# A change to a kernel

A Trainium2 kernel in raw Bass for eight cores. Each change is traced through the code before it is run; then its result is given, and at the end why.

## The inputs

From the reference program:

~~~python
kernel_name = 'mk_prb_d1_jaxref_r8_a3f553'
~~~

The reference program's inputs, by name, type and shape, before any split over the cores:

~~~text
L0_attn_hidden_states: float32 [2, 2048, 128]
L0_attn_Wqkv: float32 [128, 384]
L0_attn_bqkv: float32 [384]
L0_attn_Wout: float32 [128, 128]
L0_attn_bout: float32 [128]
L0_ffn_Wqkv: float32 [6, 128, 3072]
L0_ffn_q_scale: float32 [6, 64]
L0_ffn_k_scale: float32 [6, 64]
L0_ffn_Wo: float32 [6, 1024, 128]
L0_ffn_ln_g: float32 [6, 128]
L0_ffn_ln_b: float32 [6, 128]
L0_ffn_W1: float32 [6, 128, 682]
L0_ffn_b1: float32 [6, 682]
L0_ffn_W2: float32 [6, 341, 128]
L0_ffn_b2: float32 [6, 128]
~~~

## The kernel

This version passes the check below. Parts that the changes do not touch are left out, as marked.

~~~python
import math
from collections import namedtuple
from contextlib import ExitStack
import numpy as np
import concourse.bass as bass
from concourse import mybir
P = 128
BATCH, SEQ, D = 2, 2048, 128
DEPTH, HEADS, DH = 6, 16, 64
INNER = HEADS * DH
WIN = 32
WINS = P // WIN
HALF = DH // 2
QK_SCALE = 8.0
FF = int(D * 4 * 2 / 3)
FK = 3
FROWS = [P, P, FF - 2 * P]
NH, NDH, NM = 16, 8, 64
NL = SEQ // NM
PINV_ITERS = 6
PAIRS = NH // 2
EPS = 1e-5
CORES = 8
PER_BATCH = CORES // BATCH
REACH = 2 + WIN
SLAB_TILES = 5
SLAB = SLAB_TILES * P
HALO_TILES = 1
LOCAL = HALO_TILES + SLAB_TILES
OWN = -(-(SEQ - SLAB) // (PER_BATCH - 1))
assert OWN + REACH * (DEPTH - 1) <= SLAB
ENDS = [min(SLAB + i * OWN, SEQ) for i in range(PER_BATCH)]
# ... lines 33 to 36 left out
UH = HEADS // 2
# ... lines 38 to 44 left out
C_IDENT = C_ROT + 4 * LOCAL * DH
# ... lines 46 to 53 left out
TILES = [(layer, t) for layer in range(DEPTH) for t in range(0 if layer == 0 else HALO_TILES, LOCAL)]
FIRST = [TILES.index((layer, 0 if layer == 0 else HALO_TILES)) for layer in range(DEPTH)]
N_TILES = len(TILES)
N_UNITS = 2 * N_TILES
LAST_LAG = 8
# ... lines 59 to 62 left out
def constants(core):
    first = core % PER_BATCH == 0
    start = ENDS[core % PER_BATCH] - SLAB - HALO_TILES * P
    half = np.arange(0, DH, 2, dtype=np.float32)
# ... lines 67 to 92 left out
def after(eng, sem, n):
    if n >= 0:
        eng.wait_ge(sem, n + 1)
def run_steps(step, n_units, lag, unit, lead=0):
    for s in range(-lead, n_units + lag):
        step(lambda k: unit(s - k) if 0 <= s - k < n_units else None)
def attention_unit(g):
    n = g // 2
    return Unit(g, g % 2, n, n % 2, *TILES[n])
def plain_unit(g):
    return Unit(g, 0, g, g % 2, 0, g)
def final_unit(layer):
    return 2 * (FIRST[layer + 1] if layer + 1 < DEPTH else N_TILES) - 1 if layer >= 0 else -1
def program(nc, hid, slab, a_wqkv, a_bqkv, a_wout, a_bout, wqkv, q_scale, k_scale, wo, ln_g, ln_b, w1, b1, w2, b2,
# ... lines 107 to 109 left out
    ALU, ACT, AX = mybir.AluOpType, mybir.ActivationFunctionType, mybir.AxisListType
    ctx = ExitStack()
    with ctx:
        def sb(name, shape, dt=fp32, scope=ctx):
            return scope.enter_context(nc.sbuf_tensor(name, shape, dt))
        def sem(name):
            return ctx.enter_context(nc.semaphore(name))
        psum = ctx.enter_context(nc.psum_tensor("psum", [P, 8 * 512], fp32))
        bank = [psum[:, i * 512:(i + 1) * 512] for i in range(8)]
        xa = sb("xa", [P, LOCAL * P + 1])
        att = sb("att", [P, SLAB_TILES, D])
        consts = sb("consts", [P, C_MASK])
        rot = consts[:, C_ROT:C_IDENT].rearrange("p (k t d) -> p k t d", k=4, t=LOCAL)
        ident = consts[:, C_IDENT:C_IDENT + P]
        decay = consts[:, C_DECAY:C_DECAY + 1]
        earlier = consts[:, C_EARLIER:C_EARLIER + 1]
# ... lines 126 to 130 left out
        x_in, c_in, m_in, p_in, s_init = sem("x_in"), sem("c_in"), sem("m_in"), sem("p_in"), sem("s_init")
        s_stat, s_ln, s_norm, s_tr, s_put, f_par = (sem(n) for n in ("s_stat", "s_ln", "s_norm", "s_tr", "s_put", "f_par"))
        def rows(h):
            return slice(64 * h, 64 * h + 64)
# ... lines 135 to 157 stand in the diff
                last = nc.gpsimd.tensor_tensor(
                    tab[:, layer % 2, k, :, dst], rot[:, k, :, src * HALF:(src + 1) * HALF],
                    scales[:, k // 2, layer:layer + 1, dst].broadcast_to([P, LOCAL, HALF]), ALU.mult)
# ... lines 161 to 167 stand in the diff
            xq = sb("xq", [P, SLAB], scope=ny)
            xl = sb("xl", [P, NM], scope=ny)
            a_land, a_in = sem("a_land"), sem("a_in")
            aw = sb("aw", [P, 3 * D], scope=ny)
# ... lines 172 to 186 left out
            with ExitStack() as scope:
# ... lines 188 to 192 left out
                GROUPS = [(4 * i, 4) for i in range(CHUNKS)] + [(BT, 4), (BT + 4, LOCAL - 4)]
                BATCHES = [(0, 8), (8, LN_TILES)]
                STATS = 7
                x_first, x_zero, s_newton = sem("x_first"), sem("x_zero"), sem("s_newton")
                with nc.Block() as block:
                    @block.sync
                    def _(sp):
# ... lines 200 to 232 left out
                    def _(pool):
                        nc.gpsimd.memset(xa[64:P, 0:1], 0.0).then_inc(x_zero, 1)
                        pool.wait_ge(x_zero, 1)
                        nc.gpsimd.memset(par[:, :, :], 0.0).then_inc(f_par, 1)
                        for n in range(CHUNKS):
                            after(pool, a_kT, n)
                            c = slice(n * CHUNK, (n + 1) * CHUNK)
                            nc.gpsimd.tensor_tensor(kT_lo[:, c], kT[:, n % 2, :], kT_hi[:, c], ALU.subtract).then_inc(a_klo, 1)
                        pool.wait_ge(a_in, 64)
                        pool.wait_ge(s_init, 3)
                        nc.gpsimd.tensor_tensor(att[:, :, :], att[:, :, :], about[:, :].unsqueeze(1).broadcast_to([P, SLAB_TILES, D]),
                                                ALU.add).then_inc(a_bias, 1)
                    @block.vector
                    def _(dve):
                        mean, var, diff, r, sq = (small[:, k, :] for k in (0, 1, 2, 4, 5))
                        def moments(n):
                            first, end = BATCHES[n]
# ... lines 250 to 263 left out
                        def normalise(n):
                            first, end = BATCHES[n]
# ... lines 266 to 312 left out
                    def _(act):
# ... lines 314 to 320 left out
                        def put(n):
                            first, count = GROUPS[n]
# ... lines 323 to 334 left out
                        def step(at):
                            u = at(0)
                            if u:
                                after(act, a_k_mm, u.g)
                                after(act, a_klo, u.g - 2)
                                nc.scalar.activation(kT[:, u.slot, :], bank[2 + u.slot][:, :], ACT.Identity, bias=ab[:, 1:2])
                                nc.scalar.activation(kT_hi[:, u.n * CHUNK:(u.n + 1) * CHUNK], bank[2 + u.slot][:, :], ACT.Identity,
                                                     bias=ab[:, 1:2]).then_inc(a_kT, 1)
                                after(act, a_v_mm, u.g)
                                after(act, a_vtr, u.g - 2)
                                nc.scalar.activation(vTc[:, u.slot, :], bank[4 + u.slot][:, :], ACT.Identity,
                                                     bias=ab[:, 2:3]).then_inc(a_vT, 1)
                            u = at(1)
                            if u:
                                after(act, a_vtr, u.g)
                                nc.scalar.copy(vt[:, u.n * 4:u.n * 4 + 4, :], bank[6 + u.slot][:, :].rearrange("p (a c) -> p a c", a=4))\
                                    .then_inc(a_v, 1)
# ... lines 352 to 360 left out
                    def _(pe):
                        pe.wait_ge(c_in, 16)
                        def step(at):
                            u = at(0)
                            if u:
                                x = xb[:, u.n * CHUNK:(u.n + 1) * CHUNK]
                                after(pe, s_put, u.n)
                                after(pe, a_kT, u.g - 2)
                                nc.tensor.matmul(bank[2 + u.slot][:, :], aw[:, D:2 * D], x, start=True, stop=True).then_inc(a_k_mm, 1)
                                after(pe, a_vT, u.g - 2)
                                nc.tensor.matmul(bank[4 + u.slot][:, :], aw[:, 2 * D:3 * D], x, start=True, stop=True).then_inc(a_v_mm, 1)
                            u = at(1)
                            if u:
                                after(pe, a_vT, u.g)
                                after(pe, a_v, u.g - 2)
                                for j in range(4):
                                    last = nc.tensor.transpose(bank[6 + u.slot][:, j * P:(j + 1) * P], vTc[:, u.slot, j * P:(j + 1) * P], ident)
                                last.then_inc(a_vtr, 1)
# ... lines 379 to 403 left out
            with ExitStack() as inner:
# ... lines 405 to 411 left out
                pick = sb("pick", [P, 2, 2 * NDH], scope=inner)
                b_s, b_half, b_max, b_e, b_sum, b_rs, b_z, b_tr, b_u, b_zT, b_ztr, b_pick = (
                    sem(n) for n in ("b_s", "b_half", "b_max", "b_e", "b_sum", "b_rs", "b_z", "b_tr", "b_u", "b_zT", "b_ztr", "b_pick"))
                b_pT_act, b_pT_dve = sem("b_pT_act"), sem("b_pT_dve")
                with nc.Block() as block:
                    @block.gpsimd
                    def _(pool):
                        for k, v in enumerate((7.0, 15.0, 13.0)):
                            for h in range(2):
                                last = nc.gpsimd.tensor_scalar(idc[rows(h), k, :], ident[rows(h), rows(h)], v, None, ALU.mult)
                        last.then_inc(c_x, 1)
                    @block.vector
                    def _(dve):
# ... lines 425 to 430 stand in the diff
                            dve.wait_ge(c_x, 1)
                            dve.wait_ge(c_s, 1)
                            nc.vector.tensor_reduce(m2[:, :], s2, AX.X, ALU.max).then_inc(c_x, 1)
# ... lines 434 to 436 left out
                        def landmarks_norm():
                            dve.wait_ge(c_x, 4)
                            nc.vector.tensor_reduce(d2[:, :], e2[:, :, :], AX.X, ALU.add).then_inc(c_x, 1)
# ... lines 440 to 444 left out
                        def step(at):
# ... lines 446 to 486 left out
                    def _(act):
                        def step(at):
# ... lines 489 to 508 left out
                    def _(pe):
# ... lines 510 to 540 left out
                        def step(at):
# ... lines 542 to 574 left out
                        run_steps(step, PAIRS, 2, plain_unit)
            with ExitStack() as inner:
                x2T, viT, kvT, ti = (sb(n, [P, GR, PER, NM], scope=inner) for n in ("x2T", "viT", "kvT", "ti"))
# ... lines 578 to 584 stand in the diff
                    def product(out_bank, left_T, right, g):
                        for j in range(PER):
                            for h in range(2):
                                last = nc.tensor.matmul(out_bank[rows(h), j * NM:(j + 1) * NM], left_T[rows(h), g, j, :],
# ... lines 589 to 591 left out
                    def _(pe):
# ... lines 593 to 598 left out
                        for it in range(PINV_ITERS):
# ... lines 600 to 612 left out
                            for g in range(GR):
                                after(pe, i_t3, n + g)
                                product(bank[2 * g + 1], ti, v, g).then_inc(i_vn, 1)
# ... lines 616 to 620 left out
                        last.then_inc(y_mm_a, 1)
                    @block.sync
                    def _(sp):
                        for i in range(STAGES, PIECES):
# ... lines 625 to 631 stand in the diff
                            nc.gpsimd.tensor_copy(wqkv_hi[:, 0, c], stage[:, i % STAGES, :]).then_inc(w_high, 1)
                            pool.wait_ge(w_high, i + 1)
                            nc.gpsimd.tensor_tensor(wqkv_lo[:, 0, c], stage[:, i % STAGES, :], wqkv_hi[:, 0, c], ALU.subtract).then_inc(w_low, 1)
# ... lines 635 to 640 stand in the diff
                            n = GR * it
                            for k, (ready, done) in enumerate(((i_kv, i_t1), (i_a, i_t2), (i_b, i_t3))):
                                for g in range(GR):
                                    after(dve, ready, n + g)
                                    if k == 0:
                                        after(dve, i_vn, n + g - GR)
# ... lines 647 to 654 stand in the diff
                            after(act, c_xT, g)
                            nc.scalar.copy(x2T[:, g, :, :], lane(2 * g)).then_inc(i_v, 1)
                        for it in range(PINV_ITERS):
                            n = GR * it
                            for g in range(GR):
                                after(act, i_kvt, n + g)
                                nc.scalar.copy(kvT[:, g, :, :], lane(2 * g + 1)).then_inc(i_kvT, 1)
                            for g in range(GR):
                                after(act, i_vn, n + g)
                                nc.scalar.mul(viT[:, g, :, :], lane(2 * g + 1), 0.25).then_inc(i_v, 1)
        with ExitStack() as scope:
            def buf(name, shape, dt=fp32):
                return sb(name, shape, dt, scope)
# ... lines 668 to 672 left out
            rc, rs = (buf(n, [P, 2, 2, UH, 2, HALF]) for n in ("rc", "rs"))
# ... lines 674 to 682 left out
            oT = buf("oT", [P, 2, 2, 4, P])
            stats, mv, ve = buf("stats", [P, 2, 6]), buf("mv", [P, 2, 2]), buf("ve", [P, 2, 1])
            lv, v0, v1, vr = (buf(n, [P, 2, 1]) for n in ("lv", "v0", "v1", "vr"))
            xn = buf("xn", [P, P])
            xnT = buf("xnT", [P, P])
# ... lines 688 to 700 stand in the diff
            q_sq, k_sq, v_raw = sem("q_sq"), sem("k_sq"), sem("v_raw")
            ss_sum, ss_ready, ln_done, r0_ready = (sem(n) for n in ("ss_sum", "ss_ready", "ln_done", "r0_ready"))
            nt_sq, nt_half, r_ready = sem("nt_sq"), sem("nt_half"), sem("r_ready")
            q_used, k_used, rot_q, rot_k = sem("q_used"), sem("k_used"), sem("rot_q"), sem("rot_k")
            qn_ready, kn_ready, qT_mm, kT_mm = sem("qn_ready"), sem("kn_ready"), sem("qT_mm"), sem("kT_mm")
            qb_ready, halo_ready, kb_ready = sem("qb_ready"), sem("halo_ready"), sem("kb_ready")
            s_mm, max_done, sub_done, e_ready = (sem(n) for n in ("s_mm", "max_done", "sub_done", "e_ready"))
            den_done, rden_ready, p_ready = sem("den_done"), sem("rden_ready"), sem("p_ready")
            pT_mm, pT_ready, av_mm, oT_ready = (sem(n) for n in ("pT_mm", "pT_ready", "av_mm", "oT_ready"))
            y_mm, y_used = sem("y_mm"), sem("y_used")
            v2_ready = [sem("v2_ready0"), sem("v2_ready1")]
            v2_tail = sem("v2_tail")
            f1_mm, f1_stat, f1_mv, f1_ve, f1_ln, f1_r0, f1_nt, f1_r = (
                sem(n) for n in ("f1_mm", "f1_stat", "f1_mv", "f1_ve", "f1_ln", "f1_r0", "f1_nt", "f1_r"))
            f2_norm, f2_tr, f2_xT = (sem(n) for n in ("f2_norm", "f2_tr", "f2_xT"))
            f2_gate, f2_val, f2_gelu, f2_h, f2_y, f2_halo, f2_res = (
                sem(n) for n in ("f2_gate", "f2_val", "f2_gelu", "f2_h", "f2_y", "f2_halo", "f2_res"))
            bA, bT, bS, bX, bO, bY, bF = bank[0:2], bank[2], bank[3], bank[4], bank[5], bank[6], bank[7]
            s1 = psum[:, 0:NH * NM].rearrange("p (h m) -> p h m", m=NM)
            def before(n):
# ... lines 721 to 726 stand in the diff
                return u if u and u.half == 0 else None
# ... lines 728 to 741 stand in the diff
                                s = u.g - 2 * FIRST[layer - 1]
                                for i in range(PIECES):
                                    if max(0, 2 * FIRST[layer - 1] + i - 2) == u.g:
                                        load_wqkv(sp, layer, i)
                                if s == 9:
# ... lines 747 to 757 stand in the diff
                            after(sp, v_raw, u.g)
# ... lines 759 to 762 left out
                            for x in range(2):
                                tok, by_win = vtok[:, u.slot, x, :, :, :], v2[x * 64:x * 64 + 2 * WIN, u.slot, :, :, :, :]
                                sp.dma_start(by_win[WIN:2 * WIN, 0, :, :, :], tok[0:WIN, :, :, :]).then_inc(v2_ready[u.slot], 16)
# ... lines 766 to 772 stand in the diff
                    nc.gpsimd.memset(kb[:, :, :, P:P + WIN], 0.0).then_inc(init, 1)
                    def q_normal(u):
# ... lines 775 to 777 left out
                        nc.gpsimd.tensor_tensor(qkn[:, 0, :, :], rc[:, u.half, 0, :, :, :].rearrange("p h f d -> p h (f d)"),
                                                r[:, u.half, 0:UH].unsqueeze(2).broadcast_to([P, UH, DH]), ALU.mult).then_inc(qn_ready, 1)
# ... lines 780 to 813 left out
                    def p_normal(u):
                        after(pool, rden_ready, u.g)
                        nc.gpsimd.tensor_tensor(e[:, u.half, :, :], e[:, u.half, :, :],
                                                rden[:, u.half, :].unsqueeze(2).broadcast_to([P, UH, 2 * WIN]),
                                                ALU.mult).then_inc(p_ready, 1)
                    def own_normal(t):
# ... lines 820 to 826 stand in the diff
                        run(low_and_tables, at(0))
# ... lines 828 to 835 stand in the diff
                        after(act, f2_gate, u.n)
                        after(act, f2_h, u.n - 1)
                        for k in range(FK):
                            last = nc.scalar.activation(ge[0:FROWS[k], k, :], bX[0:FROWS[k], k * P:(k + 1) * P], ACT.Gelu,
# ... lines 840 to 913 left out
                    def v_copy(u):
# ... lines 915 to 917 left out
                            act.wait_ge(v2_ready[u.slot], V2_TILE * (u.n // 2))
# ... lines 919 to 936 stand in the diff
                        run(q_square, at(0))
                        run(exponent, at(2))
                        run(k_square, at(0))
                        run(x_high, first_half(at(-1)))
                        run(q_copy, at(1))
                        run(xn_copy, tile(at(7)))
                        run(p_copy, at(3))
                        run(k_copy, at(1))
                        run(ffn_root, tile(at(6)))
# ... lines 946 to 955 stand in the diff
                    def add_to_stream(source, t, done, scalar, op0):
                        for h in range(2):
                            dst = xa[rows(h), t * P + h:(t + 1) * P + h]
# ... lines 959 to 962 left out
                    nc.vector.tensor_tensor(par_halo[:, :], par[:, 0, B_B2:B_B2 + 1], earlier, ALU.mult).then_inc(f2_halo, 1)
# ... lines 964 to 1009 left out
                    def ffn_add(v):
# ... lines 1011 to 1013 left out
                        if v.n < HALO_TILES:
                            add_to_stream(y2, v.t, f2_halo, earlier, ALU.mult)
                            dve.wait_ge(f2_halo, 2)
                            for h in range(2):
                                dst = xa[rows(h), v.t * P + h:(v.t + 1) * P + h]
# ... lines 1019 to 1034 left out
                    def attention_add(u):
# ... lines 1036 to 1038 left out
                        else:
                            for h in range(2):
                                dst = xa[rows(h), u.t * P + h:(u.t + 1) * P + h]
# ... lines 1042 to 1053 left out
                    def newton(u, f):
# ... lines 1055 to 1063 left out
                        if u:
                            after(dve, nt_sq, u.g)
                            nc.vector.scalar_tensor_tensor(out=r1[:, :], in0=r1[:, :], scalar=-0.5 * R_SCALE ** 2,
                                                           in1=ss[:, h, :], op0=ALU.mult, op1=ALU.mult).then_inc(nt_half, 1)
                        if f:
                            after(dve, f1_nt, 2 * f.n)
                            nc.vector.scalar_tensor_tensor(out=v1[:, i, :], in0=v1[:, i, :], scalar=-0.5, in1=ve[:, i, :], op0=ALU.mult,
                                                           op1=ALU.mult).then_inc(f1_nt, 1)
                        if u:
# ... lines 1073 to 1075 left out
                            nc.vector.scalar_tensor_tensor(out=r[:, h, :], in0=r1[:, :], scalar=1.5, in1=r0[:, h, :],
                                                           op0=ALU.add, op1=ALU.mult).then_inc(r_ready, 1)
                        if f:
# ... lines 1079 to 1091 stand in the diff
                            .then_inc(d_sub, 1)
                    def own_denominators(t):
# ... lines 1094 to 1103 stand in the diff
                        run(ffn_aggregate, tile(at(6)))
                        run(subtract, at(2))
                        run(ffn_normal, tile(at(7)))
                        run(ffn_variance, tile(at(6)))
                        run(ffn_add, tile(at(8)))
                        run(q_rotate, at(0))
                        run(squares, at(0))
                        run(denominators, at(2))
                        run(attention_add, tile(at(5)))
                        run(reciprocals, at(2))
# ... lines 1114 to 1123 stand in the diff
                        c, lb = slice(first + u.half * UW, first + (u.half + 1) * UW), u.layer % 2
# ... lines 1125 to 1134 left out
                    def k_turn(u):
                        after(pe, kn_ready, u.g)
                        after(pe, qb_ready, u.g)
                        for c in range(UP):
                            last = nc.tensor.transpose(bT[:, c * P:(c + 1) * P], qkn[:, 1, 2 * c:2 * c + 2, :].rearrange("p a d -> p (a d)"), ident)
                        last.then_inc(kT_mm, 1)
                    def v_project(u):
# ... lines 1142 to 1148 stand in the diff
                    def scores(u):
# ... lines 1150 to 1153 left out
                        for c in range(UP):
                            for w in range(WINS):
                                i = ((c // 2 * 2 + w // 2) * 2 + c % 2) * 2 * WIN
                                for a in range(2):
                                    at_row = (w % 2 * 2 + a) * WIN
                                    last = nc.tensor.matmul(
                                        bS[at_row:at_row + WIN, i:i + 2 * WIN], qb[rows(a), c, w * WIN:(w + 1) * WIN],
# ... lines 1161 to 1167 stand in the diff
                    def x_turn(u):
                        after(pe, y_used, u.n)
                        after(pe, f2_xT, u.n - 1)
                        nc.tensor.transpose(bF[:, 0:P], xa[:, u.t * P:(u.t + 1) * P], ident).then_inc(f1_mm, 1)
# ... lines 1172 to 1177 left out
                    def q_project(u):
                        if u.half == 0:
                            pe.wait_ge(w_low, pieces_done(u.layer))
                            after(pe, xs_low, u.n)
# ... lines 1182 to 1196 stand in the diff
                            after(pe, f2_gelu, (u.g - 5) // 2)
                        for i in range(4):
                            last = nc.tensor.transpose(bX[:, i * P:(i + 1) * P], e[:, u.half, 2 * i:2 * i + 2, :].rearrange("p a d -> p (a d)"), ident)
                        last.then_inc(pT_mm, 1)
                    def xn_turn(u):
                        after(pe, f2_norm, u.n)
                        nc.tensor.transpose(bF[:, P:2 * P], xn[:, :], ident).then_inc(f2_tr, 1)
                    def q_turn(u):
                        after(pe, qn_ready, u.g)
                        after(pe, kb_ready, u.g - 1)
                        for c in range(UP):
# ... lines 1208 to 1213 stand in the diff
                        pe.wait_ge(v2_tail, V2_TAIL * (u.n + 1))
# ... lines 1215 to 1218 left out
                        for a in range(2):
                            for w in range(WINS):
                                for h in range(2):
                                    last = nc.tensor.matmul(
                                        by_pair[rows(h), a, :, w, :], v2[:, u.slot, w, u.half, a * 2 + h, :],
# ... lines 1224 to 1239 stand in the diff
                        after(pe, d_sub, t - 1)
                        for c in range(2):
# ... lines 1242 to 1267 stand in the diff
                        run(scores, at(2))
                        run(value, tile(at(8)))
                        run(x_turn, tile(at(6)))
                        run(k_project, at(0))
                        run(q_project, at(0))
                        run(ffn_out, tile(at(8)))
                        run(p_turn, at(3))
                        run(xn_turn, tile(at(7)))
# ... lines 1276 to 1307 stand in the diff
    import concourse.bacc as bacc
# ... lines 1309 to 1315 left out
shared["L0_ffn_Wo"].reshape(DEPTH, HEADS // 2, P, D).transpose(0, 2, 1, 3))
    in_maps = []
    for core in range(CORES):
        batch, end = x[core // PER_BATCH], ENDS[core % PER_BATCH]
        start = end - SLAB - HALO_TILES * P
        before = np.zeros((max(-start, 0), D), x.dtype)
# ... lines 1322 to 1330 left out
    for core in range(CORES):
        i = core % PER_BATCH
        own = ENDS[i] - (ENDS[i - 1] if i else 0)
        parts.append(r.results[core]["out_x"][SLAB - own:])
    return np.concatenate(parts).reshape(BATCH, SEQ, D)
~~~

## The check

Each version is built for the chip and then run in the instruction-level simulator with its race detector on. The run must end, and the outputs must be finite and agree with the reference within bounds. A version can fail by a data race, a semaphore race, a deadlock, NaN or inf, wrong values, a read of memory that it has not written, or a refusal by the build. The simulator fills memory that was never written with NaN and refuses most reads of bytes that still belong to an earlier tile.

## Change 1, to the kernel above

~~~diff
--- before.py
+++ after.py
@@ -135,23 +135,23 @@
         stage = sb("stage", [P, STAGES, PIECE])
         wqkv_hi, wqkv_lo = sb("wqkv_hi", [P, 2, 3 * INNER], part), sb("wqkv_lo", [P, 2, 3 * INNER], part)
         w1_sb = sb("w1_sb", [P, 2, 2 * FF])
-        w2_sb = sb("w2_sb", [P, FK, D])
-        wo_sb = sb("wo_sb", [P, HEADS // 2, D])
+        w2_sb = sb("w2_sb", [P, 2, FK, D])
+        wo_sb = sb("wo_sb", [P, 2, HEADS // 2, D])
         tab = sb("tab", [P, 2, 4, LOCAL, DH])
         w_in = [sem(f"w_in{k}") for k in range(STAGES)]
-        wo_in, w1_in, w2_in = sem("wo_in"), sem("w1_in"), sem("w2_in")
+        wo_in, w1_in, w2_in = ([sem(f"{n}{k}") for k in range(2)] for n in ("wo_in", "w1_in", "w2_in"))
         w_high, w_low, f_tab = (sem(n) for n in ("w_high", "w_low", "f_tab"))
         def load_wqkv(sp, layer, i):
             k = (PIECES * layer + i) % STAGES
             after(sp, w_low, PIECES * layer + i - STAGES)
             sp.dma_start(stage[:, k, :], wqkv[layer, :, i * PIECE:(i + 1) * PIECE]).then_inc(w_in[k], 16)
         def load_wo(sp, layer):
-            sp.dma_start(wo_sb[:, :, :], wo[layer, :, :, :]).then_inc(wo_in, 16)
+            sp.dma_start(wo_sb[:, layer % 2, :, :], wo[layer, :, :, :]).then_inc(wo_in[layer % 2], 16)
         def load_w1(sp, layer):
-            sp.dma_start(w1_sb[:, layer % 2, :], w1[layer, :, :]).then_inc(w1_in, 16)
+            sp.dma_start(w1_sb[:, layer % 2, :], w1[layer, :, :]).then_inc(w1_in[layer % 2], 16)
         def load_w2(sp, layer):
-            sp.dma_start(w2_sb[:, 0:2, :], w2[layer, 0:2 * P, :].rearrange("(c p) n -> p c n", p=P)).then_inc(w2_in, 16)
-            sp.dma_start(w2_sb[0:FROWS[2], 2, :], w2[layer, 2 * P:FF, :]).then_inc(w2_in, 16)
+            sp.dma_start(w2_sb[:, layer % 2, 0:2, :], w2[layer, 0:2 * P, :].rearrange("(c p) n -> p c n", p=P)).then_inc(w2_in[layer % 2], 16)
+            sp.dma_start(w2_sb[0:FROWS[2], layer % 2, 2, :], w2[layer, 2 * P:FF, :]).then_inc(w2_in[layer % 2], 16)
         def make_table(layer, k):
             for hf in range(2):
                 dst, src = slice(hf * HALF, (hf + 1) * HALF), (hf + k) % 2
@@ -161,7 +161,10 @@
             last.then_inc(f_tab, 1)
         qTa = sb("qTa", [P, SLAB])
         klb = sb("klb", [P, NH, NM])
-        yp = sb("yp", [P, PAIRS, P + 2 * NDH])
+        yb, yT = sb("yb", [P, P]), sb("yT", [P, P])
+        yw = sb("yw", [P, PAIRS, D])
+        parity = sb("parity", [P, 2])
+        wout2 = sb("wout2", [P, 2, D])
         awout = sb("awout", [P, D])
         with ExitStack() as ny:
             xb = sb("xb", [P, SEQ], scope=ny)
@@ -425,6 +428,8 @@
                         s2 = bank[7][:, 0:PAIRS * NM].rearrange("p (n m) -> p n m", m=NM)
                         nc.vector.tensor_reduce(pick[:, :, :], ident.rearrange("p (g a c) -> p a c g", g=4, a=2), AX.X, ALU.add)\
                             .then_inc(b_pick, 1)
+                        dve.wait_ge(b_pick, 1)
+                        nc.vector.tensor_reduce(parity[:, :], pick[:, :, :], AX.X, ALU.add)
                         nc.vector.tensor_tensor(klb[:, :, :], kl[:, :].unsqueeze(1).broadcast_to([P, NH, NM]),
                                                 consts[:, C_HEAD:C_HEAD + NH].unsqueeze(2).broadcast_to([P, NH, NM]), ALU.mult)
                         def landmarks_max():
@@ -578,7 +583,7 @@
                 c_xT = sem("c_xT")
                 i_v, i_kv, i_kvt, i_kvT, i_t1, i_a, i_t2, i_b, i_t3, i_vn = (
                     sem(n) for n in ("i_v", "i_kv", "i_kvt", "i_kvT", "i_t1", "i_a", "i_t2", "i_b", "i_t3", "i_vn"))
-                y_mm_a, y_zero = sem("y_mm_a"), sem("y_zero")
+                y_mm_a = sem("y_mm_a")
                 with nc.Block() as block:
                     def lane(b):
                         return bank[b][:, 0:PER * NM].rearrange("p (j c) -> p j c", j=PER)
@@ -625,7 +630,6 @@
                             load_wqkv(sp, 0, i)
                     @block.gpsimd
                     def _(pool):
-                        nc.gpsimd.memset(yp[:, :, :], 0.0).then_inc(y_zero, 1)
                         for i in range(PIECES):
                             c = slice(i * PIECE, (i + 1) * PIECE)
                             pool.wait_ge(w_in[i % STAGES], 16 * (i // STAGES + 1))
@@ -635,6 +639,8 @@
                         pool.wait_ge(p_in, 16 * N_LOADS)
                         for k in range(4):
                             make_table(0, k)
+                        for a in range(2):
+                            nc.gpsimd.tensor_scalar(wout2[:, a, :], awout[:, :], parity[:, a:a + 1], None, ALU.mult)
                     @block.vector
                     def _(dve):
                         for it in range(PINV_ITERS):
@@ -647,8 +653,7 @@
                                     nc.vector.tensor_tensor(ti[:, g, :, :], idc[:, k, :].unsqueeze(1).broadcast_to([P, PER, NM]),
                                                             lane(2 * g), ALU.subtract).then_inc(done, 1)
                         dve.wait_ge(y_mm_a, 1)
-                        dve.wait_ge(y_zero, 1)
-                        nc.vector.tensor_copy(yp[:, :, 0:2 * NDH], bank[0][:, 0:PAIRS * 2 * NDH].rearrange("p (n c) -> p n c", c=2 * NDH))
+                        nc.vector.tensor_copy(yb[:, :], bank[0][:, 0:PAIRS * 2 * NDH])
                     @block.scalar
                     def _(act):
                         for g in range(GR):
@@ -688,13 +693,13 @@
             ge = buf("ge", [P, FK, P])
             hb = buf("hb", [P, FK, P])
             TABLE_AT = {1: (0,), 8: (1,), 9: (2, 3)}
-            OWN_START = N_UNITS
             p1 = buf("p1", [P, 2, NH, NM])
-            p1T = buf("p1T", [P, PAIRS, P])
-            oTa = buf("oTa", [P, P])
+            p1T = rc[:, :, :, :, :, :].rearrange("p a b h f d -> p (a b h f d)").rearrange("p (s n c) -> p s n c", s=2, n=PAIRS)
             m1, d1, rd1 = buf("m1", [P, NH]), buf("d1", [P, NH]), buf("rd1", [P, 2, NH])
-            d_s, d_max, d_sub, d_e, d_sum, d_rd, d_n, d_tr, d_pT, d_o, d_oT, d_y, d_add = (sem(n) for n in (
-                "d_s", "d_max", "d_sub", "d_e", "d_sum", "d_rd", "d_n", "d_tr", "d_pT", "d_o", "d_oT", "d_y", "d_add"))
+            d_s, d_max, d_sub, d_e, d_sum, d_rd, d_n, d_tr, d_pT, d_o, d_add = (sem(n) for n in (
+                "d_s", "d_max", "d_sub", "d_e", "d_sum", "d_rd", "d_n", "d_tr", "d_pT", "d_o", "d_add"))
+            y_tr, y_T, y_fold, y_ready = sem("y_tr"), sem("y_T"), sem("y_fold"), sem("y_ready")
+            fin_mm, fin_add, fin_out = sem("fin_mm"), sem("fin_add"), sem("fin_out")
             init, zeros = sem("init"), sem("zeros")
             xs_high, xs_low = sem("xs_high"), sem("xs_low")
             q_mm, k_mm, v_mm = sem("q_mm"), sem("k_mm"), sem("v_mm")
@@ -721,6 +726,10 @@
                 return TILES.index((TILES[n][0] - 1, TILES[n][1]))
             def pieces_done(layer):
                 return PIECES * (layer + 1)
+            def own_out(t):
+                return (bF, bY)[t % 2][:, 2 * P:3 * P]
+            def fin_half(t, h):
+                return (bF, bY)[h][:, 3 * P + 64 * (t % 2):3 * P + 64 * (t % 2) + 64]
             def tile(u):
                 return u if u and u.half == 1 else None
             def first_half(u):
@@ -728,14 +737,13 @@
             def run(block, u):
                 if u is not None:
                     block(u)
-            def pipeline(step):
-                for s in range(-1, N_UNITS + LAST_LAG):
-                    step(lambda k: attention_unit(s - k) if 0 <= s - k < N_UNITS else None,
-                         lambda k: s - k - OWN_START if 0 <= s - k - OWN_START < SLAB_TILES else None)
+            def pipeline(step, first, end):
+                for s in range(first, end):
+                    step(lambda k: attention_unit(s - k) if 0 <= s - k < N_UNITS else None)
             with nc.Block() as block:
                 @block.sync
                 def _(sp):
-                    def step(at, own):
+                    def step(at):
                         u = at(0)
                         if u:
                             for layer in range(1, DEPTH):
@@ -747,11 +755,9 @@
                                     after(sp, f2_gate, final_unit(layer - 2) // 2)
                                     after(sp, f2_val, final_unit(layer - 2) // 2)
                                     load_w1(sp, layer)
-                                if u.g == 2 * FIRST[layer] + 4:
-                                    after(sp, y_mm, FIRST[layer] - 1)
+                                    after(sp, y_mm, final_unit(layer - 2) // 2)
                                     load_wo(sp, layer)
-                                if u.g == 2 * FIRST[layer] + 8:
-                                    after(sp, f2_y, FIRST[layer] - 1)
+                                    after(sp, f2_y, final_unit(layer - 2) // 2)
                                     load_w2(sp, layer)
                         if u and u.half == 1:
                             sp.wait_ge(init, 1)
@@ -766,7 +772,11 @@
                                 for w in range(1, WINS):
                                     sp.dma_start(by_win[:, w, :, :, :], tok[(w - 1) * WIN:(w + 1) * WIN, :, :, :])\
                                         .then_inc(v2_ready[u.slot], 16)
-                    pipeline(step)
+                    pipeline(step, -1, N_UNITS)
+                    for t in range(SLAB_TILES):
+                        after(sp, fin_add, t)
+                        sp.dma_start(out[t * P:(t + 1) * P, :], att[:, t, :]).then_inc(fin_out, 16)
+                    sp.wait_ge(fin_out, 16 * SLAB_TILES)
                 @block.gpsimd
                 def _(pool):
                     nc.gpsimd.memset(vtok[:, 1, :, :, :, :], 0.0)
@@ -820,7 +830,7 @@
                         after(pool, d_rd, t)
                         nc.gpsimd.tensor_tensor(p1[:, t % 2, :, :], p1[:, t % 2, :, :],
                                                 rd1[:, t % 2, :].unsqueeze(2).broadcast_to([P, NH, NM]), ALU.mult).then_inc(d_n, 1)
-                    def step(at, own):
+                    def step(at):
                         run(q_normal, at(1))
                         run(k_sine, at(1))
                         run(k_normal, at(1))
@@ -828,8 +838,10 @@
                         run(q_sine, at(0))
                         run(x_low, first_half(at(-1)))
                         run(p_normal, at(2))
-                        run(own_normal, own(1))
-                    pipeline(step)
+                    pipeline(step, -1, N_UNITS)
+                    pipeline(step, N_UNITS, N_UNITS + LAST_LAG + 1)
+                    for t in range(SLAB_TILES):
+                        own_normal(t)
                 @block.scalar
                 def _(act):
                     def gelu(u):
@@ -919,18 +931,21 @@
                         if u.n >= 1:
                             act.wait_ge(v2_tail, V2_TAIL * u.n)
                         nc.scalar.copy(vtok[:, u.slot, :, u.half, :, :], bA[0][:, :].rearrange("p (x c d) -> p x c d", x=2, d=DH)).then_inc(v_raw, 1)
-                    def own_o_copy(t):
-                        after(act, d_o, t)
-                        after(act, d_y, t - 1)
-                        nc.scalar.copy(oTa[:, :], bT[:, 0:P]).then_inc(d_oT, 1)
+                    def y_copy():
+                        act.wait_ge(y_tr, 1)
+                        nc.scalar.copy(yT[:, :], bX[:, 0:P]).then_inc(y_T, 1)
+                    def y_fold_copy():
+                        act.wait_ge(y_fold, 1)
+                        folded = psum[:, 4 * 512:8 * 512].rearrange("p (b c) -> p b c", b=4)[:, :, P:3 * P]
+                        nc.scalar.copy(yw[:, :, :].rearrange("p (b a) c -> p b (a c)", b=4), folded).then_inc(y_ready, 1)
                     def own_exponent(t):
                         after(act, d_sub, t)
                         nc.scalar.activation(p1[:, t % 2, :, :], p1[:, t % 2, :, :], ACT.Exp).then_inc(d_e, 1)
                     def own_p_copy(t):
                         after(act, d_tr, t)
-                        after(act, d_o, t - 1)
-                        nc.scalar.copy(p1T[:, :, :], psum[:, 2 * 512:4 * 512].rearrange("p (n c) -> p n c", n=PAIRS)).then_inc(d_pT, 1)
-                    def step(at, own):
+                        after(act, d_o, t - 2)
+                        nc.scalar.copy(p1T[:, t % 2, :, :], psum[:, 2 * 512:4 * 512].rearrange("p (n c) -> p n c", n=PAIRS)).then_inc(d_pT, 1)
+                    def step(at):
                         run(gelu, tile(at(8)))
                         run(w_high_part, at(0))
                         run(k_halo, at(1))
@@ -946,10 +961,14 @@
                         run(o_copy, at(4))
                         run(qk_root, at(0))
                         run(v_copy, at(0))
-                        run(own_o_copy, own(2))
-                        run(own_exponent, own(0))
-                        run(own_p_copy, own(1))
-                    pipeline(step)
+                    y_copy()
+                    pipeline(step, -1, 1)
+                    y_fold_copy()
+                    pipeline(step, 1, N_UNITS)
+                    pipeline(step, N_UNITS, N_UNITS + LAST_LAG + 1)
+                    for t in range(SLAB_TILES):
+                        own_exponent(t)
+                        own_p_copy(t)
                 @block.vector
                 def _(dve):
                     s_view = bS[:, :].rearrange("p (h c) -> p h c", c=2 * WIN)
@@ -1079,13 +1098,11 @@
                             after(dve, f1_nt, 2 * f.n + 1)
                             nc.vector.scalar_tensor_tensor(out=vr[:, i, :], in0=v1[:, i, :], scalar=1.5, in1=v0[:, i, :], op0=ALU.add,
                                                            op1=ALU.mult).then_inc(f1_r, 1)
-                    def own_add(t):
-                        after(dve, d_y, t)
-                        nc.vector.tensor_tensor(att[:, t, :], bS[:, 0:D], att[:, t, :], ALU.add).then_inc(d_add, 1)
-                    def own_subtract(t):
+                    def own_maximum(t):
                         after(dve, d_s, t)
                         after(dve, d_sub, t - 1)
                         nc.vector.tensor_reduce(m1[:, :], s1, AX.X, ALU.max).then_inc(d_max, 1)
+                    def own_subtract(t):
                         after(dve, d_max, t)
                         after(dve, d_tr, t - 2)
                         nc.vector.tensor_tensor(p1[:, t % 2, :, :], s1, m1[:, :].unsqueeze(2).broadcast_to([P, NH, NM]), ALU.subtract)\
@@ -1094,10 +1111,21 @@
                         after(dve, d_e, t)
                         after(dve, d_rd, t - 1)
                         nc.vector.tensor_reduce(d1[:, :], p1[:, t % 2, :, :], AX.X, ALU.add).then_inc(d_sum, 1)
+                    def own_reciprocals(t):
                         after(dve, d_sum, t)
                         after(dve, d_n, t - 2)
                         nc.vector.reciprocal(rd1[:, t % 2, :], d1[:, :]).then_inc(d_rd, 1)
-                    def step(at, own):
+                    def own_add(t):
+                        after(dve, d_o, t)
+                        nc.vector.tensor_tensor(att[:, t, :], own_out(t), att[:, t, :], ALU.add).then_inc(d_add, 1)
+                    def fin_add_x(t):
+                        after(dve, fin_mm, t)
+                        after(dve, d_add, t)
+                        for h in range(2):
+                            dst = att[:, t, 64 * h:64 * h + 64]
+                            last = nc.vector.tensor_tensor(dst, fin_half(t, h), dst, ALU.add)
+                        last.then_inc(fin_add, 1)
+                    def step(at):
                         run(maximum, at(2))
                         run(hidden, tile(at(8)))
                         run(ffn_moments, tile(at(6)))
@@ -1114,10 +1142,16 @@
                         run(guard, at(0))
                         run(k_rotate, at(0))
                         newton(at(0), tile(at(6)))
-                        run(own_add, own(2))
-                        run(own_subtract, own(0))
-                        run(own_denominators, own(0))
-                    pipeline(step)
+                    pipeline(step, -1, N_UNITS)
+                    pipeline(step, N_UNITS, N_UNITS + LAST_LAG + 1)
+                    for t in range(SLAB_TILES):
+                        own_maximum(t)
+                        own_subtract(t)
+                        own_denominators(t)
+                        own_reciprocals(t)
+                        own_add(t)
+                    for t in range(SLAB_TILES):
+                        fin_add_x(t)
                 @block.tensor
                 def _(pe):
                     def project(u, out_bank, first, done):
@@ -1142,7 +1176,7 @@
                         after(pe, q_used, u.g)
                         project(u, bA[0][:, :], 2 * INNER, v_mm)
                     def gate(u):
-                        pe.wait_ge(w1_in, 16 * (u.layer + 1))
+                        pe.wait_ge(w1_in[u.layer % 2], 16 * (u.layer // 2 + 1))
                         after(pe, f2_xT, u.n)
                         after(pe, pT_ready, min(u.g + 4, N_UNITS - 1))
                         up(u, bX, FF, f2_gate)
@@ -1161,7 +1195,7 @@
                                         kb[rows(a), u.half, c, w * WIN:w * WIN + 2 * WIN], start=False, stop=True, skip_group_check=True)
                         last.then_inc(s_mm, 1)
                     def value(u):
-                        pe.wait_ge(w1_in, 16 * (u.layer + 1))
+                        pe.wait_ge(w1_in[u.layer % 2], 16 * (u.layer // 2 + 1))
                         after(pe, f2_xT, u.n)
                         after(pe, oT_ready, min(u.g + 3, N_UNITS - 1))
                         up(u, bO, 0, f2_val)
@@ -1182,15 +1216,16 @@
                         after(pe, v_raw, u.g - 1)
                         project(u, bA[0][:, :], 0, q_mm)
                     def ffn_out(u):
-                        pe.wait_ge(w2_in, 32 * (u.layer + 1))
+                        pe.wait_ge(w2_in[u.layer % 2], 32 * (u.layer // 2 + 1))
                         after(pe, f2_h, u.n)
                         after(pe, y_used, min(u.n + 1, N_TILES - 1))
                         after(pe, f2_res, u.n - 1)
                         for k in range(FK):
-                            last = nc.tensor.matmul(bY[:, P:2 * P], w2_sb[0:FROWS[k], k, :], hb[0:FROWS[k], k, :],
+                            last = nc.tensor.matmul(bY[:, P:2 * P], w2_sb[0:FROWS[k], u.layer % 2, k, :], hb[0:FROWS[k], k, :],
                                                     start=(k == 0), stop=(k == FK - 1))
                         last.then_inc(f2_y, 1)
                     def p_turn(u):
+                        pe.wait_ge(y_ready, 1)
                         after(pe, p_ready, u.g)
                         after(pe, pT_ready, u.g - 1)
                         if u.half == 0:
@@ -1208,6 +1243,7 @@
                             last = nc.tensor.transpose(bT[:, c * P:(c + 1) * P], qkn[:, 0, 2 * c:2 * c + 2, :].rearrange("p a d -> p (a d)"), ident)
                         last.then_inc(qT_mm, 1)
                     def weighted(u):
+                        pe.wait_ge(y_ready, 1)
                         pe.wait_ge(zeros, 1)
                         after(pe, pT_ready, u.g)
                         pe.wait_ge(v2_ready[u.slot], V2_TILE * (u.n // 2 + 1))
@@ -1224,16 +1260,25 @@
                                         pT[:, u.half, a * 2 + w // 2, w % 2 * 2 + h, :, :], start=True, stop=True)
                         last.then_inc(av_mm, 1)
                     def project_out(u):
-                        pe.wait_ge(wo_in, 16 * (u.layer + 1))
+                        pe.wait_ge(wo_in[u.layer % 2], 16 * (u.layer // 2 + 1))
                         after(pe, oT_ready, u.g)
                         if u.half == 0:
                             after(pe, y_used, u.n - 1)
                             after(pe, f2_res, u.n - 2)
                         for c in range(4):
-                            last = nc.tensor.matmul(bY[:, 0:P], wo_sb[:, u.half * 4 + c, :], oT[:, u.slot, u.half, c, :],
+                            last = nc.tensor.matmul(bY[:, 0:P], wo_sb[:, u.layer % 2, u.half * 4 + c, :], oT[:, u.slot, u.half, c, :],
                                                     start=(u.half == 0 and c == 0), stop=(u.half == 1 and c == 3))
                         if u.half == 1:
                             last.then_inc(y_mm, 1)
+                    def y_turn():
+                        nc.tensor.transpose(bX[:, 0:P], yb[:, :], ident).then_inc(y_tr, 1)
+                    def y_folds():
+                        pe.wait_ge(y_T, 1)
+                        for i in range(4):
+                            r = slice(32 * i, 32 * i + 32)
+                            last = nc.tensor.matmul(bank[4 + i][:, P:3 * P], yT[r, :],
+                                                    wout2[r, :, :].rearrange("p a d -> p (a d)"), start=True, stop=True)
+                        last.then_inc(y_fold, 1)
                     def own_scores(t):
                         after(pe, v_raw, N_UNITS - 1)
                         after(pe, k_used, N_UNITS - 1)
@@ -1242,26 +1287,30 @@
                             last = nc.tensor.matmul(bA[c][:, :], qTa[:, t * P:(t + 1) * P],
                                                     klb[:, c * UH:(c + 1) * UH, :].rearrange("p h m -> p (h m)"), start=True, stop=True)
                         last.then_inc(d_s, 1)
-                    def own_project(t):
-                        after(pe, d_oT, t)
-                        nc.tensor.matmul(bS[:, 0:D], oTa[:, :], awout[:, :], start=True, stop=True).then_inc(d_y, 1)
                     def own_turn(t):
                         after(pe, kb_ready, N_UNITS - 1)
                         after(pe, sub_done, N_UNITS - 1)
-                        after(pe, d_oT, t - 1)
-                        after(pe, d_add, t - 1)
+                        after(pe, d_pT, t - 1)
                         after(pe, d_n, t)
                         for c in range(PAIRS):
                             last = nc.tensor.transpose(psum[:, 2 * 512 + c * P:2 * 512 + (c + 1) * P],
                                                        p1[:, t % 2, 2 * c:2 * c + 2, :].rearrange("p h m -> p (h m)"), ident)
                         last.then_inc(d_tr, 1)
                     def own_weighted(t):
+                        pe.wait_ge(y_ready, 1)
                         after(pe, d_pT, t)
+                        after(pe, d_add, t - 2)
                         for c in range(PAIRS):
-                            last = nc.tensor.matmul(bT[:, 0:P], yp[:, :, :].rearrange("p n c -> p (n c)")[:, c * P:(c + 1) * P], p1T[:, c, :],
-                                                    start=(c == 0), stop=(c == PAIRS - 1))
+                            last = nc.tensor.matmul(own_out(t), p1T[:, t % 2, c, :], yw[:, c, :], start=(c == 0), stop=(c == PAIRS - 1))
                         last.then_inc(d_o, 1)
-                    def step(at, own):
+                    def fin_turn(t):
+                        after(pe, f2_res, FIRST[DEPTH - 1] + t)
+                        after(pe, fin_add, t - 2)
+                        for h in range(2):
+                            at = (HALO_TILES + t) * P + h
+                            last = nc.tensor.transpose(fin_half(t, h), xa[rows(h), at:at + P], ident[rows(h), rows(h)])
+                        last.then_inc(fin_mm, 1)
+                    def step(at):
                         run(k_turn, at(2))
                         run(v_project, at(1))
                         run(gate, tile(at(8)))
@@ -1276,32 +1325,17 @@
                         run(q_turn, at(1))
                         run(weighted, at(4))
                         run(project_out, at(5))
-                        run(own_scores, own(0))
-                        run(own_project, own(2))
-                        run(own_turn, own(1))
-                        run(own_weighted, own(1))
-                    pipeline(step)
-            fin_mm, fin_add, fin_out = sem("fin_mm"), sem("fin_add"), sem("fin_out")
-            with nc.Block() as block:
-                @block.tensor
-                def _(pe):
-                    for h in range(2):
-                        for t in range(SLAB_TILES):
-                            at = (HALO_TILES + t) * P + h
-                            last = nc.tensor.transpose(bank[h][:, 64 * t:64 * t + 64], xa[rows(h), at:at + P], ident[rows(h), rows(h)])
-                        last.then_inc(fin_mm, 1)
-                @block.vector
-                def _(dve):
-                    for h in range(2):
-                        after(dve, fin_mm, h)
-                        dst = att[:, :, 64 * h:64 * h + 64]
-                        nc.vector.tensor_tensor(dst, bank[h][:, 0:SLAB_TILES * 64].rearrange("p (t d) -> p t d", d=64), dst, ALU.add)\
-                            .then_inc(fin_add, 1)
-                @block.sync
-                def _(sp):
-                    after(sp, fin_add, 1)
-                    sp.dma_start(out.rearrange("(n p) d -> p n d", p=P), att[:, :, :]).then_inc(fin_out, 16)
-                    sp.wait_ge(fin_out, 16)
+                    y_turn()
+                    pipeline(step, -1, 1)
+                    y_folds()
+                    pipeline(step, 1, N_UNITS)
+                    pipeline(step, N_UNITS, N_UNITS + LAST_LAG + 1)
+                    for t in range(SLAB_TILES):
+                        own_scores(t)
+                        own_turn(t)
+                        own_weighted(t)
+                    for t in range(SLAB_TILES):
+                        fin_turn(t)
 _SHARED = ["L0_attn_Wqkv", "L0_attn_bqkv", "L0_attn_Wout", "L0_attn_bout", "L0_ffn_Wqkv", "L0_ffn_q_scale", "L0_ffn_k_scale",
            "L0_ffn_Wo", "L0_ffn_ln_g", "L0_ffn_ln_b", "L0_ffn_W1", "L0_ffn_b1", "L0_ffn_W2", "L0_ffn_b2"]
 def kernel(**inputs):
~~~

### Trace

1. Hunks in diff order.
 - `w2_sb`, `wo_sb` gain a two-slot dim; `wo_in`, `w1_in`, `w2_in` become pairs of semaphores indexed by `layer % 2`.
 - `yp` is replaced by `yb`, `yT`, `yw`, `parity`, `wout2`. The DVE computes `parity` from `pick`, Pool builds `wout2`, and the DVE copies bank 0 to `yb`. `y_zero` goes.
 - `p1T` becomes a two-slot view of `rc`; `oTa`, `d_oT`, `d_y` go; `y_*` and `fin_*` semaphores arrive.
 - `own_out(t)` is columns 256:384 of bank 7 (even t) or 6 (odd t). `fin_half(t, h)` is a 64-column piece of columns 384:512 of bank 7 (h=0) or 6 (h=1).
 - `pipeline` takes bounds, and the own-attention work leaves the steps for loops after them.
 - SP loads wo and w2 beside w1 and stores the output per tile. PE gets `y_turn`, `y_folds`, `fin_turn`. The final Block goes.

2. Weight slots. Layers 0, 2, 4 use slot 0 and 1, 3, 5 use slot 1. The waits `16 * (u.layer // 2 + 1)` and `32 * (u.layer // 2 + 1)` give 16, 32, 48 and 32, 64, 96, the full totals. Could layer 2 overwrite layer 0 early? With 6 tiles in layer 0, `final_unit(0) // 2` is 11 // 2 = 5, its last tile; `y_mm` and `f2_y` reach that before the load. SP waits near unit 21, while `ffn_out` of unit 11 runs at step 19, so there is no circular wait.

3. The fold algebra. `pick[p,a,c]` is 1 where (p // 16) % 2 == a and p % 16 == c. Reducing over c leaves `parity[p,a]`, and `b_pick` orders the two DVE instructions. `wout2[r,a,:]` keeps the 16 rows of pair 2i+a inside rows 32i..32i+31. With K=32, M=128, N=256, bank 4+i receives pairs 2i and 2i+1, and `y_fold_copy` places them at `(b a)`. The old `yp` put pair n at columns 144n - 128n = 16n, the same row of `awout`. So `p1T.T @ yw` equals the old two-step product, already token-major. The values agree.

4. Banks during the fold. `y_turn` writes bank 4, ACT copies it, and `y_folds` waits `y_T`. The four matmuls sit in different row tiles but in four different banks, so no row-tile collision arises. ACT then reads banks 4 to 7. The first later writers are `p_turn` (bank 4, step 3) and `weighted` (bank 5, step 4), both of which wait `y_ready`; banks 6 and 7 come after those on PE. ACT's `v_copy` of unit 0 waits for `v_project` at PE step 1, after `y_folds`; `y_folds` itself waits only for `y_copy`, the first ACT item, and the PE steps before it need of ACT only `x_high` of step -1, ahead of `v_copy`. No deadlock here.

5. Does `p1T` overwrite live `rc`? The view has 2·8·128 = 2048 elements, as `rc` has 2·2·8·2·32 = 2048. `q_turn` and `k_turn` wait on `qn_ready` and `kn_ready` of every unit before `own_turn` runs, and ACT writes after `d_tr`. The old contents are dead. Slot reuse is closed by `after(act, d_o, t - 2)`.

6. Pipeline bounds. The old last step was N_UNITS+7; the new one is N_UNITS+8, whose `at(8)` gives None. The SP lines printed use only `at(0)`. N_TILES = 6 + 5·5 = 31, FIRST[5] = 26, so `fin_turn` waits for tiles 26 to 30, each the right one.

7. The own loop. Trip 0: scores, max, subtract, exp, sum, reciprocal, normalise, turn, copy, weighted, add. Each link has a wait on the previous one. `own_turn` waits `d_pT` t-1 before rewriting banks 2 and 3. `own_weighted(2)` returns to bank 7 and waits `d_add` 0; `own_add(1)` reads bank 6, another bank. At t=1 bank 6 was last read by `ffn_add`, earlier in the DVE's FIFO than the reciprocal that leads to `d_n` 1. These accesses are ordered by bank.

8. What replaces the removed final Block's barrier and banks? Before, PE filled bank 0 for h=0 and bank 1 for h=1, and the DVE read bank 0 only after PE had left it. Now PE issues `own_weighted(4)`, which ends in bank 7 with `d_o`, and then `fin_turn(0)`. Its waits are `f2_res` for tile 26, long past, and `fin_add` at -2, which is skipped. The transpose writes bank 7 columns 384:448. The DVE, released by the same `d_o`, runs `own_add(4)`, reading `own_out(4)` in bank 7 columns 256:384. No wait on `d_add` 4 stands in front of `fin_turn`.

9. Could rows separate them? Both the transpose output and the DVE read cover all 128 partitions, so every quadrant is shared. The Trainium skill's PSUM page states that TensorE writing while VectorE reads one bank and quadrant raises PSUM_COLLISION even at disjoint columns, and calls for guarding by bank × quadrant.

10. The same gap recurs in the next trips. `fin_turn(1)` waits for nothing new (`fin_add` -1) and writes bank 7 columns 448:512, then bank 6, while `fin_add_x(0)`, released by `fin_mm` 1, reads columns 384:448 of both. `fin_turn(2)` waits for `fin_add` 0 only, so it may overlap `fin_add_x(1)`; likewise up to t=4. The bytes are disjoint through `t % 2`, but the banks are not. Elsewhere the code orders by bank: `x_turn` waits `f2_xT` for the other columns of bank 7, and `ffn_out` waits `y_used` for the other columns of bank 6.

11. Remaining places. `fin_add_x(t)` waits `d_add` t, and the store of `att[:, t, :]` waits `fin_add` t, so the SBUF side is ordered. `wout2` reads `parity` one Block after it is written. Persistent SBUF grows by 1536 + 4096 + 6152 - 4608 = 7176 bytes per partition, less 4608 once `p1T` and `oTa` go in the last scope; the total cannot be formed because many allocations are left out.

12. Weighing. Arithmetic, slots and waits hold up to the tail. The first fault met is the unordered pair `fin_turn(0)` against `own_add(4)` in bank 7, repeated by each `fin_turn(t)` against `fin_add_x(t-1)`. Both sides of the first pair are released as `own_weighted(4)` ends, so overlap is likely. The forecast is a race report for a PSUM bank conflict; a pass remains possible if only overlapping bytes are compared.

Verdict before the run: it fails with a data race (chance of passing: 24 in 100).

### Result

The version failed with a data race.

~~~text
PsumBankConflict: PSUM bank conflict (core 0): DVE READ(psum) and the earlier PE WRITE(psum) both use PSUM bank 7, partitions 0-31, and nothing orders them: the earlier instruction is PE instruction #5957 and engine DVE is only synchronized with PE instructions through #5954.
Prior Instruction I-17247 :  PE Matmult wait:S[f2_res]>=28 out=[dt.float32@psum_set+4032:[[4096, 128], [1, 64]]] in=[dt.float32@consts_set+1536:[[1698, 64], [1, 64]], dt.float32@xa_set+256:[[769, 64], [1, 128]]] start_tensor_calc=True stop_tensor_calc=True is_transpose=True tile_size=(64, 128) tile_position=(0, 0) 
Current Instruction I-10212 : DVE TensorTensor wait:S[d_o]>=5 out=[dt.float32@att_set+512:[[640, 128], [1, 128]]] in=[dt.float32@psum_set+3840:[[4096, 128], [1, 128]], dt.float32@att_set+512:[[640, 128], [1, 128]]] op=AluOpType.add  update:S[d_add]++1
~~~

## Trying a fix

Steps 8 to 10 found this. `d_o>=5` and `att_set+512` mark `own_add(4)`; `f2_res>=28`, `xa_set+256` and `psum_set+4032` mark the first half of `fin_turn(1)`, both in bank 7. `fin_turn` needs waits on the last `d_add` and on `fin_add` t-1.

~~~diff
--- before.py
+++ after.py
@@ -1306,5 +1306,6 @@
                     def fin_turn(t):
                         after(pe, f2_res, FIRST[DEPTH - 1] + t)
-                        after(pe, fin_add, t - 2)
+                        after(pe, d_add, SLAB_TILES - 1)
+                        after(pe, fin_add, t - 1)
                         for h in range(2):
                             at = (HALO_TILES + t) * P + h
~~~

The first wait puts all reads by `own_add` before the first final transpose; the second puts each `fin_add_x(t-1)` before `fin_turn(t)`, for banks 6 and 7 alike. No cycle arises: `own_add(4)` needs only `d_o`, and `fin_add_x(t-1)` needs only `fin_mm` t-1 and `d_add`. No space or count changes. The remaining risk is a fault that the first one hid, perhaps resting on left-out lines. Chance of passing: 88 in 100.

The patched version passed the check.

The run confirms that the two waits order the tail for the check; the patched version was not run on a chip. The patch cures the fault. Its waits are slightly coarser than the banks need: `fin_add` counts once for both halves, so the bank 7 half of `fin_turn(t)` also waits for the bank 6 read of `fin_add_x(t-1)`. It gives up the overlap of `fin_turn(t)` with `own_add(4)` and with `fin_add_x(t-1)`, so the column alternation by `t % 2` in `fin_half` no longer buys any. No run tested either wait alone.

## Why change 1 failed

The deciding rule, from the message and the Trainium skill's PSUM page, goes by bank and 32-partition quadrant, not by bytes. The page says that TensorE writing while VectorE reads raises an error even at disjoint columns, with wrong reads. A chip run in which the two overlap would therefore be harmed. Before the change, the boundary between the two Blocks kept `own_add` ahead of the final transposes.

The trace in hindsight. The forecast was right. Steps 8 and 9 decided it: bank 7 is shared and "No wait on `d_add` 4 stands in front of `fin_turn`".

Step 12 put first `fin_turn(0)` against `own_add(4)`; that pair is just as unordered, but the message names `fin_turn(1)`, a pairing the trace did not list.

Step 10 is false in "waits for nothing new" and "waits for `fin_add` 0 only": `fin_turn(1)` also waits `f2_res` ≥ 28 and `fin_turn(2)` ≥ 29, neither of which orders the DVE's reads.

Step 7's claim about `ffn_add` rests on left-out lines. The result settles step 12's doubt: disjoint columns do not escape the check. No message showed the second pair, `fin_turn(t)` against `fin_add_x(t-1)`; the patched version orders it too, by waiting `fin_add` t-1.

To carry over. When a change removes a Block boundary and packs a later phase's PSUM outputs into spare columns of a bank still being read, check that every access by another engine is ordered before or after each access to that bank and quadrant, not only to those columns.
